# A change to a kernel

A Trainium2 kernel in raw Bass. Each change is traced through the code before it is run; then its result is given, and at the end why.

## The inputs

From the reference program:

~~~python
kernel_name = 'mk_gnn_preln_d2_gnn_r64_388e84'
~~~

The reference program's inputs, by name, type and shape:

~~~text
x: float32 [50000, 256]
src: int32 [12500]
dst: int32 [12500]
edge_attr_64: float32 [12500, 64]
edge_weight: float32 [12500]
L0_gnn_ln_g: float32 [256]
L0_gnn_ln_b: float32 [256]
L0_gnn_Wq: float32 [256, 256]
L0_gnn_bq: float32 [256]
L0_gnn_Wk: float32 [256, 256]
L0_gnn_bk: float32 [256]
L0_gnn_Wv: float32 [256, 256]
L0_gnn_bv: float32 [256]
L0_gnn_Wo: float32 [256, 256]
L0_gnn_bo: float32 [256]
L0_gnn_Wdk: float32 [256, 64]
L0_gnn_bdk: float32 [256]
L0_gnn_Wdv: float32 [256, 64]
L0_gnn_bdv: float32 [256]
L1_gnn_W: float32 [256, 256]
L1_gnn_b: float32 [256]
L1_gnn_W1: float32 [256, 256]
L1_gnn_b1: float32 [256]
L1_gnn_W2: float32 [256, 256]
L1_gnn_b2: float32 [256]
~~~

## The kernel

This version passes the check below. Parts that the changes do not touch are left out, as marked.

~~~python
from contextlib import ExitStack
import concourse.bass as bass
from concourse import mybir
P = 128
D = 256
R = 64
N = 50000
E = 12500
KC = D // P
EC = -(-E // P)
ET = E - (EC - 1) * P
G = 4
GN = G * P
NG = -(-N // GN)
GT = (N - (NG - 1) * GN) // G
COLS = NG * G
ROWS = NG * GN
assert ROWS - N >= P
MESSAGE_STEPS = 7
QUAD_STEPS = 2
NODE_STEPS = 11
EP = EC // 2
Q = 4
NQ = -(-EC // Q)
SPARE = ROWS - N
AHEAD = 5
FILLS_FIRST = 64
FILLS_STEP = 8
CUTOFF = 5.0
EPS = 1e-5
PI = 3.14159265358979
# ... lines 32 to 35 left out
ALU = mybir.AluOpType
ACT = mybir.ActivationFunctionType
class Step:
    def __init__(self, off, reg=None, unroll=1):
        self.off, self.reg, self.unroll = off, reg, unroll
    def back(self, n):
        return Step(self.off - n, self.reg, self.unroll)
    def within(self, count):
        return self.reg is not None or 0 <= self.off < count
    def past(self, n):
        return self.reg is not None or self.off >= n
    def value(self, add=0, times=1):
        if self.reg is None:
            return (self.off + add) * times
        return self.reg * (self.unroll * times) + (self.off + add) * times
    def slot(self, ring):
        return self.off % ring
    def pair(self):
        return self.off // 2 % 2
    def turns(self, ring, times=16, add=1):
        if self.reg is None:
            return times * (self.off // ring + add)
        return self.reg * (times * (self.unroll // ring)) + times * (self.off // ring + add)
def run_steps(eng, count, depth, unroll, warm, body, start=0, head=None):
    first = -(-(depth + warm) // unroll)
    last = (count - 1) // unroll
    for s in range(start, first * unroll):
        body(Step(s))
    if head is not None:
        eng.addr_align(256, offset=head, max_nops=0)
    with eng.Fori(first, last) as reg:
        for u in range(unroll):
            body(Step(u, reg, unroll))
    for s in range(last * unroll, count + depth):
        body(Step(s))
def build(nc, x, src, dst, edge_attr, edge_weight, ln_g, ln_b, Wq, bq, Wk, bk, Wv, bv, Wo, bo,
          Wdk, bdk, Wdv, bdv, W, b, W1, b1, W2, b2, out):
    ctx = ExitStack()
    with ctx:
        def sb(name, shape, dt=F32):
            return ctx.enter_context(nc.sbuf_tensor(name, shape, dt))
        def ring(name, n, shape, dt=F32):
            return [sb(f"{name}{i}", shape, dt) for i in range(n)]
        def sem(name):
            return ctx.enter_context(nc.semaphore(name))
        def sems(name, n):
            return [sem(f"{name}_{i}") for i in range(n)]
        sums0 = nc.dram_tensor("sums0_dram", (ROWS + P, D), F32).ap()
        sums1 = nc.dram_tensor("sums1_dram", (N + Q * SPARE, D), F32).ap()
        keys = nc.dram_tensor("keys_dram", (EC * P,), F32).ap()
        bank = ctx.enter_context(nc.psum_tensor("bank", [P, 8, 512], F32))
        identity = sb("identity", [P, P])
        earlier = sb("earlier", [P, Q * P])
        before, lower = earlier[:, (Q - 2) * P:], earlier[:, (Q - 1) * P:]
        ones = sb("ones", [P, P])
        minus_half = sb("minus_half", [P, 2 * G])
        half_pi = sb("half_pi", [P, 1])
        kept = sb("kept", [P, EC, D])
        room = kept[:, :, :].rearrange("p c d -> p (c d)")
        early, late = [0], [0]
        def place(taken, shape, dt=F32):
# ... lines 97 to 111 left out
        def temp(shape, dt=F32):
            return place(early, shape, dt)
# ... lines 114 to 134 left out
        ew_f = sb("ew_f", [P, EC])
        node_i = sb("node_i", [P, EC, 2], I32)
        e_key = temp([EC, P], I32)
        e_keyf = temp([EC, P])
# ... lines 139 to 174 left out
        CG = ring("cg_", 3, [P, G, 2 * D])
# ... lines 176 to 178 left out
        XS = [CG[1][:, i // 2, i % 2 * D:(i % 2 + 1) * D] for i in range(4)]
# ... lines 180 to 186 left out
        VE = ring("ve_", 2, [P, 4, 2, 1])
        RS = ring("rs_", 2, [P, 3, 2, 1])
        nbz = ring("nbz_", 2, [P, 2, 2])
        zT = ring("zT_", 2, [P, 2 * KC, P])
        DS = ring("ds_", 2, [P, 2 * D])
        KD = ring("kd_", 2, [P, D])
# ... lines 193 to 197 left out
        EQ = [ring(f"eq{i}_", 2, [P, (i + 1) * P]) for i in range(2)]
        MSG = ring("msg_", 2, [P, D])
        ST = ring("stt_", 2, [P, 2, KC, P])
        UB4 = sb("ub4", [P, 4, D])
        UB = [UB4[:, i, :] for i in range(4)]
# ... lines 203 to 207 left out
        (m_st1, m_mv1, m_nm1, m_ve1, m_h, m_st2, m_mv2, m_ve, m_rs, m_nb, m_z, m_keep, m_T, m_zT, m_D, m_kv, m_q,
         m_ds, m_kd, m_at, m_sa, m_aa, m_eq, m_cnt, m_fst, m_idx, m_msg, m_S, m_ST, m_U, m_UB) = [
            sem("m_" + n) for n in ("st1 mv1 nm1 ve1 h st2 mv2 ve rs nb z keep T zT D kv q ds kd at sa aa eq cnt fst "
                                    "idx msg S ST U UB").split()]
        m_sc = sem("m_sc")
        C0 = [CG[1][:, 2 * i:2 * i + 2, :].rearrange("p a d -> p (a d)").rearrange("p (c d) -> p c d", d=D)
              for i in range(2)]
        H1e = [CG[2][:, 2 * i:2 * i + 2, :].rearrange("p a d -> p (a d)").rearrange("p (c d) -> p c d", d=D)
# ... lines 216 to 222 left out
        EN = [[KD[q] if i == 1 else sb(f"en{i}_{q}", [P, (i + 1) * P]) for i in range(Q)] for q in range(2)]
        sidx2 = ring("sidx2_", 4, [P, Q], I32)
        row_k = ring("row_k_", 2, [P, Q * P])
        HT = [z[:, :, :].rearrange("p a d -> p (a d)") for z in Z2]
# ... lines 227 to 232 left out
        UB2 = [[UB4[:, 0:2, :], UB4[:, 2:4, :]],
               [t[:, :, :, :].rearrange("p i c e -> p (i c e)").rearrange("p (i d) -> p i d", d=D) for t in ST]]
        n_row, n_key, n_c0, n_sc = sems("n_row", 2), sems("n_key", 2), sems("n_c0", 2), sem("n_sc")
        (n_x1, n_st, n_mv, n_ve, n_rs, n_nb, n_h, n_cnt, n_en, n_fst, n_idx, n_U, n_UB, n_ht, n_look,
         n_sel, n_norm, n_root, n_turn) = [
            sem("n_" + n) for n in "x1 st mv ve rs nb h cnt en fst idx U UB ht look sel norm root turn".split()]
        def part(width):
            return place(late, [P, width])
        X = [part(G * D) for _ in range(4)]
        X1 = [part(G * D) for _ in range(8)]
        H = [part(G * D) for _ in range(2)]
        H1 = [part(G * D) for _ in range(2)]
        AG = [part(G * D) for _ in range(2)]
        hT = [part(KC * GN) for _ in range(2)]
        rT = [part(KC * GN) for _ in range(2)]
        ROOMS = -(-late[0] // D)
        assert ROOMS <= Q * (NQ - 2)
        rooms = [t[:, 2 * i:2 * i + 2, :].rearrange("p a d -> p (a d)") for t in CG for i in range(2)]
        OUT = rooms[0:2]
# ... lines 252 to 260 left out
        def pass_on(eng, *waits):
            for s, v in waits:
                eng.wait_ge(s, v)
            if not all(isinstance(v, int) for _, v in waits):
                eng.sem_inc(s_pass)
        def group(t, k, parts=P):
            return t[bass.ds(k.value(0, GN), parts * G), :].rearrange("(p j) d -> p (j d)", j=G)
        def parts_of(k):
            return GT if k.reg is None and k.off == NG - 1 else P
        def chunks(k):
            return EC - Q * (NQ - 1) if k.reg is None and k.off == NQ - 1 else Q
        def quad(t, k, *i):
            return t[(slice(None), bass.ds(k.value(0, Q), chunks(k)), *i)]
        def last_quads(messages2, nodes):
            for i in range(AHEAD):
                if i == 0:
                    messages2(Step(NQ))
                if i == 2:
                    messages2(Step(NQ + 1))
                nodes(Step(i))
        block = ctx.enter_context(nc.Block())
        @block.sync
        def _(sp):
            sp.wait_ge(s_zero, 1)
            full = (EC - 1) * P
            for i, t in enumerate((src, dst, edge_weight)):
                to = e_rows[:, i, :] if t.dtype == F32 else e_rows[:, i, :].bitcast(I32)
                sp.dma_start(to[0:EC - 1, :], t[0:full].rearrange("(c p) -> c p", p=P)).then_inc(s_rows, 16)
                sp.dma_start(to[EC - 1:EC, 0:ET], t[full:E].rearrange("(c p) -> c p", c=1)).then_inc(s_rows, 16)
            sp.wait_ge(s_zero, 2)
            for r in range(G):
# ... lines 292 to 310 left out
            for i in range(FILLS_FIRST):
                sp.dma_start(group(sums0, Step(i)), rows_b).then_inc(s_fill, 16)
            sp.dma_start(sums0[ROWS:ROWS + P, :], rows_b[:, 0:D]).then_inc(s_fill, 16)
            sp.wait_ge(s_key, 1)
            sp.dma_start(keys.rearrange("(c p) -> c p", p=P), e_keyf[:, :]).then_inc(s_keys, 16)
            for i in range(1, Q):
                sp.dma_start(sums1[N + i * SPARE:N + i * SPARE + P, :], rows_0[:, 0:D]).then_inc(s_fill1, 16)
            LATER = 4
            def load_edges(s):
                k = s
                q = k.slot(2)
                if k.within(EP):
                    wide = E - (EP - 1) * 2 * P if k.reg is None and k.off == EP - 1 else 2 * P
                    if k.past(2):
                        pass_on(sp, (m_D, k.value(-1, 2)))
                    sp.dma_start(aT[q][0:R, 0:wide], edge_attr[:, bass.ds(k.value(0, 2 * P), wide)]
                                 ).then_inc(m_attr[q], 16)
                    if k.past(2):
                        pass_on(sp, (m_eq, k.value(-1)))
                    sp.dma_start(row_d[q][:, 0:wide],
                                 dst[bass.ds(k.value(0, 2 * P), wide)].rearrange("(a e) -> a e", a=1)
                                 .broadcast_to([P, wide])).then_inc(m_row[q], 16)
                k = s.back(LATER)
                if k.within(EP):
                    for i in range(2):
                        sp.dma_start(sums1[bass.ds(k.value(0, 2 * GN) + i * GN, GN), :]
                                     .rearrange("(p j) d -> p (j d)", j=G), rows_0).then_inc(s_fill1, 16)
            assert NG == EC == 2 * EP
            run_steps(sp, EP, LATER, 2, 2, load_edges)
            def load_src(s):
                k = s
                if k.within(NQ):
                    wide = chunks(k) * P
                    if k.past(2):
                        pass_on(sp, (n_ht, k.value(-1)))
                    elif not k.past(1):
                        sp.wait_ge(s_keys, 16)
                    sp.dma_start(row_k[k.slot(2)][:, 0:wide],
                                 keys[bass.ds(k.value(0, Q * P), wide)].rearrange("(a e) -> a e", a=1)
                                 .broadcast_to([P, wide])).then_inc(n_key[k.slot(2)], 16)
                    if k.past(2):
                        pass_on(sp, (n_en, k.value(-1)))
                    rows = E - (NQ - 1) * Q * P if k.reg is None and k.off == NQ - 1 else Q * P
                    sp.dma_start(row_s[k.slot(2)][:, 0:rows],
                                 src[bass.ds(k.value(0, Q * P), rows)].rearrange("(a e) -> a e", a=1)
                                 .broadcast_to([P, rows])).then_inc(n_row[k.slot(2)], 16)
            run_steps(sp, NQ, 0, 4, 4, load_src)
            sp.wait_ge(n_h, ROOMS // Q)
            STORE = NODE_STEPS + 1
            def nodes(s):
                k = s
                if k.within(NG):
                    if k.past(4):
                        pass_on(sp, (g_xh, k.value(-3)))
                    sp.dma_start(X[k.slot(4)][0:parts_of(k), :], group(x, k, parts_of(k))
                                 ).then_inc(g_x[k.slot(4)], 16)
                k = s.back(5)
                if k.within(NG):
                    if not k.past(1):
                        sp.wait_ge(n_sc, 16 * EC)
                    if k.past(4):
                        pass_on(sp, (g_ag, k.value(-3)))
                    sp.dma_start(S1[k.slot(4)][0:parts_of(k), :], group(sums1, k, parts_of(k))
                                 ).then_inc(g_s1[k.slot(4)], 16)
                k = s.back(STORE)
                if k.within(NG):
                    pass_on(sp, (g_fin, k.value(1)))
                    sp.dma_start(group(out, k, parts_of(k)), OUT[k.slot(2)][0:parts_of(k), :]
                                 ).then_inc(g_out[k.slot(2)], 16)
            run_steps(sp, NG, STORE + 1, 8, 4, nodes)
            for q in range(2):
                sp.wait_ge(g_out[q], 16 * ((NG - q + 1) // 2))
        @block.gpsimd
        def _(pool):
            c = [0]
            def link(ins):
                c[0] += 1
                ins.then_inc(s_const, 1)
                pool.wait_ge(s_const, c[0])
            link(pool.memset(ones[:, :], 1.0))
            link(pool.memset(earlier[:, 0:(Q - 1) * P], 1.0))
            link(pool.affine_select(out=identity[:, :], in_=ones[:, :], compare_op=ALU.is_equal, fill=0.0,
                                    base=0, pattern=[[-1, P]], channel_multiplier=1))
            link(pool.affine_select(out=lower, in_=ones[:, :], compare_op=ALU.is_gt, fill=0.0,
                                    base=0, pattern=[[-1, P]], channel_multiplier=1))
            link(pool.iota(edge_no[:, :], [[P, EC]], base=0, channel_multiplier=1))
            link(pool.iota(iota_i[:, :], [[1, COLS]], base=0, channel_multiplier=0))
            link(pool.iota(dump_i[:, :], [[SPARE, Q]], base=N, channel_multiplier=1))
            link(pool.memset(minus_half[:, :], -0.5))
            last_node = pool.to_reg(N - 1)
            last_row = pool.to_reg(ROWS + P - 1)
            last_row1 = pool.to_reg(N + Q * SPARE - 1)
            def inv_sqrt(var, to, ready, done, k):
                width = var.shape[1]
                pool.wait_ge(ready, k.value(1))
                pool.tensor_tensor(to, var, minus_half[:, 0:width].rearrange("p (a b) -> p a b", b=1),
                                   ALU.pow).then_inc(done, 1)
            def scatter_add(sums, idx, rows, bound, done):
                pool.indirect_dma_start(sums, bass.IndirectOffsetOnAxis(idx, 0), rows, None,
                                        bounds_check=bound, compute_op=ALU.add).then_inc(done, 16)
            def gather(to, table, idx, bound, done):
                pool.indirect_dma_start(to, None, table, bass.IndirectOffsetOnAxis(idx, 0), bounds_check=bound,
                                        oob_is_err=True).then_inc(done, 16)
            def gather_x(p):
                if p >= 2:
                    pool.wait_ge(m_h, p - 1)
                for k in (2 * p, 2 * p + 1):
                    gather(XS[k % 4], x, node_i[:, k, 1:2], last_node, m_x[p % 2])
                    gather(kept[:, k, :], x, node_i[:, k, 0:1], last_node, m_x[p % 2])
            def messages(p):
                if p < EP:
                    gather_x(p)
                k = p - 7
                if 0 <= k < EP:
                    pool.wait_ge(m_UB, k + 1)
                    pool.wait_ge(m_idx, k + 1)
                    if k >= 1:
                        pool.wait_ge(m_sc, 32 * k)
                    else:
                        pool.wait_ge(s_fill, 16 * (NG + 1))
                    for i in range(2):
                        scatter_add(sums0, sidx[:, 2 * k + i:2 * k + i + 1], UB[2 * (k % 2) + i], last_row, m_sc)
                k = p - 2
                if 0 <= k < EP:
                    if k >= 2:
                        pool.wait_ge(m_keep, k - 1)
                        pool.wait_ge(m_z, 2 * k - 2)
                    pool.wait_ge(m_ve, k + 1)
                    pool.tensor_tensor(RS[k % 2][:, :, :, :].rearrange("p a b c -> p (a b) c"),
                                       VE[k % 2][:, 1:4, :, :].rearrange("p a b c -> p (a b) c"),
                                       minus_half[:, 0:6].rearrange("p (a b) -> p a b", b=1), ALU.pow).then_inc(m_rs, 1)
            pool.wait_ge(m_ib, 1)
            for p in range(EP + MESSAGE_STEPS):
                messages(p)
            pool.wait_ge(m_sc, 16 * EC)
            def messages2(s):
                p = s.off
                if p < NQ:
                    if p >= 2:
                        pool.wait_ge(n_x1, p - 1)
                    for i in range(chunks(Step(p))):
                        gather(C0[p % 2][:, i, :], sums0, node_i[:, Q * p + i, 0:1], last_row, n_c0[p % 2])
                k = p - 2
                if 0 <= k < NQ:
                    pool.wait_ge(n_UB, k + 1)
                    pool.wait_ge(n_idx, k + 1)
                    if k >= 1:
                        pool.wait_ge(n_sc, 16 * Q * k)
                    else:
                        pool.wait_ge(s_fill1, 16 * (NG + Q - 1))
                    for i in range(chunks(Step(k))):
                        scatter_add(sums1, sidx2[k % 4][:, i:i + 1], UB2[k % 2][i // 2][:, i % 2, :], last_row1, n_sc)
            for p in range(NQ):
                messages2(Step(p))
            def nodes(s):
                k = s.back(2)
                if k.within(NG):
                    pass_on(pool, (g_h, k.value(1)))
                    if k.past(8):
                        pass_on(pool, (g_fin, k.value(-7)))
                    pool.tensor_tensor(X1[k.slot(8)], X[k.slot(4)], H[k.slot(2)], ALU.add).then_inc(g_xh, 1)
                    pass_on(pool, (g_xh, k.value(1)))
                    pool.dma_start(X1[k.slot(8)][0:parts_of(k), :], group(sums0, k, parts_of(k)),
                                   accum_op=ALU.add).then_inc(g_s0[k.slot(4)], 16)
                k = s
                if k.within(NG + 4):
                    if k.reg is None and k.off > NG + 1:
                        pool.wait_ge(g_h1, k.value(-5))
                    inv_sqrt(b_ve[k.slot(2)][:, :, :], b_rs[k.slot(2)][:, :, :], g_ve, g_rs, k)
            last_quads(messages2, nodes)
            run_steps(pool, NG, NODE_STEPS, 8, 4, nodes, start=AHEAD)
        @block.vector
        def _(dve):
            c = [0]
            def link(ins):
                c[0] += 1
                ins.then_inc(s_dve, 1)
                dve.wait_ge(s_dve, c[0])
            dve.memset(e_rows[:, :, :], 0.0).then_inc(s_zero, 1)
            dve.memset(fill_0, 0.0).then_inc(s_zero, 1)
            link(dve.memset(half_pi[:, :], PI / 2))
            link(dve.memset(first_row[:, :], 0.0))
            link(dve.memset(first_row[0:1, :], 1.0))
            dve.wait_ge(s_const, 8)
            link(dve.tensor_copy(iota_c[:, :], iota_i[:, :]))
            link(dve.tensor_copy(iota_p[:, :], iota_i[:, 0:P]))
            link(dve.tensor_copy(dump_f[:, :], dump_i[:, :]))
            link(dve.tensor_scalar(valid[:, :], edge_no[:, :], float(E), None, ALU.is_lt))
            for i in range(2):
                link(dve.memset(aT[i][R:R + 1, :], 1.0))
                link(dve.memset(Z2[i][:, :, 0:1], 1.0))
                link(dve.memset(row_d[i][:, :], 0))
                link(dve.memset(row_s[i][:, :], 0))
            dve.wait_ge(s_rows, 96)
            dve.tensor_copy(e_rowf[:, :, :], e_rows[:, 0:2, :].bitcast(I32)).then_inc(s_endsf, 1)
            link(dve.tensor_scalar(e_key[:, :], e_rows[:, 1, :].bitcast(I32), 2, P - 1, ALU.logical_shift_right,
                                   ALU.bitwise_and))
            dve.tensor_copy(e_keyf[:, :], e_key[:, :]).then_inc(s_key, 1)
            link(dve.tensor_scalar(part_f[:, :], dump_f[:, 0:1], float(-N), None, ALU.add))
            dve.wait_ge(s_pre_pe, 1)
            for i, t in enumerate((src_f, dst_f, ew_f)):
                link(dve.tensor_copy(t[:, :], bank[:, 0, i * P:i * P + EC]))
            link(dve.tensor_copy(node_i[:, :, 0], dst_f[:, :]))
            link(dve.tensor_copy(node_i[:, :, 1], src_f[:, :]))
            link(dve.tensor_scalar(key_i[:, :, :], node_i[:, :, :], 2, P - 1, ALU.logical_shift_right,
                                   ALU.bitwise_and))
            link(dve.tensor_copy(pkey[:, :, :], key_i[:, :, :]))
            link(dve.tensor_scalar(key_i[:, :, :], node_i[:, :, :], 9, 2, ALU.logical_shift_right,
                                   ALU.logical_shift_left))
            link(dve.tensor_scalar(key_j[:, :, :], node_i[:, :, :], G - 1, None, ALU.bitwise_and))
            link(dve.tensor_tensor(ckey[:, :, :], key_i[:, :, :], key_j[:, :, :], ALU.add))
            for i in range(2):
                link(dve.tensor_scalar(off_d[:, :].rearrange("p (c a) -> p c a", a=2)[:, :, i],
                                       dst_f[:, :].rearrange("p (c a) -> p c a", a=2)[:, :, i],
                                       dump_f[:, i:i + 1], None, ALU.subtract))
            for i in range(Q):
                link(dve.tensor_scalar(off_s[:, i:EC:Q], src_f[:, i:EC:Q], dump_f[:, i:i + 1], None, ALU.subtract))
            for t in (off_d, off_s):
                link(dve.tensor_tensor(t[:, :], t[:, :], valid[:, :], ALU.mult))
            link(dve.tensor_scalar(away[:, :], valid[:, :], -1000.0, 1000.0, ALU.mult, ALU.add))
            link(dve.tensor_tensor(pkey[:, :, 1], pkey[:, :, 1], away[:, :], ALU.add))
            dve.sem_inc(m_ib)
            link(dve.tensor_copy(ew_low[0][:, :], ew_f[:, :]))
            link(dve.tensor_copy(ew_part[:, :, 0], ew_low[0][:, :]))
            link(dve.tensor_tensor(ew_part[:, :, 2], ew_f[:, :], ew_part[:, :, 0], ALU.subtract))
            link(dve.tensor_copy(ew_low[1][:, :], ew_part[:, :, 2]))
            link(dve.tensor_copy(ew_part[:, :, 1], ew_low[1][:, :]))
            link(dve.tensor_tensor(ew_part[:, :, 2], ew_part[:, :, 2], ew_part[:, :, 1], ALU.subtract))
            link(dve.tensor_scalar(away[:, :], ew_f[:, :], -1.0, None, ALU.mult))
            link(dve.tensor_tensor(away[:, :], away[:, :], ew_f[:, :], ALU.max))
            link(dve.tensor_scalar(cut[:, :], away[:, :], PI / CUTOFF, None, ALU.mult))
            link(dve.tensor_scalar(turns_i[:, :], cut[:, :], 0.5 / PI, None, ALU.mult))
            link(dve.tensor_copy(away[:, :], turns_i[:, :]))
            link(dve.scalar_tensor_tensor(cut[:, :], away[:, :], -2 * PI, cut[:, :], ALU.mult, ALU.add))
            link(dve.tensor_scalar(away[:, :], cut[:, :], -1.0, None, ALU.mult))
            link(dve.tensor_tensor(cut[:, :], cut[:, :], away[:, :], ALU.max))
            link(dve.tensor_scalar(away[:, :], cut[:, :], -1.0, 2 * PI, ALU.mult, ALU.add))
            link(dve.tensor_tensor(cut[:, :], cut[:, :], away[:, :], ALU.min))
            dve.tensor_scalar(cut[:, :], cut[:, :], 0.0, PI, ALU.max, ALU.min).then_inc(s_cos, 1)
            dve.wait_ge(s_cos, 2)
            link(dve.tensor_scalar(cut[:, :], cut[:, :], 0.5, 0.5, ALU.mult, ALU.add))
            link(dve.tensor_scalar(away[:, :], ew_f[:, :], CUTOFF, None, ALU.is_lt))
            link(dve.tensor_tensor(cut[:, :], cut[:, :], away[:, :], ALU.mult))
            link(dve.tensor_tensor(cut[:, :], cut[:, :], valid[:, :], ALU.mult))
            def col(t, k, i=None):
                if i is not None:
                    return t[:, bass.ds(k.value(0), 1), i]
                at0 = t[:, bass.ds(k.value(0), 1)]
                return at0 if len(t.shape) == 2 else at0.rearrange("p a b -> p (a b)")
            def hot(s):
                k = s
                q = k.slot(4)
                if k.past(4):
                    dve.wait_ge(s_hotmm, k.value(-3))
                dve.tensor_scalar(hot_p[q][:, 0, :], iota_p[:, :], col(pkey, k, 1), None, ALU.is_equal)
                dve.tensor_copy(ew_now[q][:, :], ew_part[:, bass.ds(k.value(0), 1), :]
                                .rearrange("p a b -> p (a b)")).then_inc(s_hot, 1)
                dve.tensor_scalar(hot_c[q][:, :], iota_c[:, :], col(ckey, k, 1), None, ALU.is_equal)
                dve.tensor_scalar(hot_p[q][:, 1, :], iota_p[:, :], col(pkey, k, 1), col(ew_part, k, 0),
                                  ALU.is_equal, ALU.mult).then_inc(s_hot, 1)
# ... lines 571 to 587 left out
            def pair_of(t, k, *i):
                return t[(slice(None), bass.ds(k.value(0, 2), 2), *i)]
            def weights():
                dve.wait_ge(s_pre_pe, 8)
                for i, w in enumerate((0, 512)):
                    wide = min(512, 3 * D - w)
                    for c in range(KC):
                        link(dve.tensor_tensor(qkv_w[:, c, w:w + wide], qkv_w[:, c, w:w + wide], bank[:, i, 0:wide],
                                               ALU.subtract))
                link(dve.tensor_tensor(qkv_w[0:1, 0, 0:2 * D], rows[:, 0:2 * D], bank[0:1, 4, :], ALU.add))
                dve.tensor_tensor(qkv_w[0:1, 0, 2 * D:3 * D], rows[:, 2 * D:3 * D], bank[0:1, 5, 0:D],
                                  ALU.add).then_inc(s_ready, 1)
            def messages(s):
# ... lines 601 to 603 left out
                if a.within(EP):
# ... lines 605 to 608 left out
                    for i in range(2):
                        ins = dve.bn_stats(st1[q][:, 1, i, :], kept[:, bass.ds(a.value(0, 2) + i, 1), :]
                                           .rearrange("p a d -> p (a d)"))
                    ins.then_inc(m_st1, 1)
                def key(i):
                    q = m.slot(2)
                    dve.wait_ge(m_kv, m.value(0, 2) + i + 1)
                    dve.wait_ge(m_ds, m.value(0, 2) + i + 1)
                    dve.tensor_tensor(KD[i][:, :], bank[:, 2 + i, 0:D], DS[i][:, 0:D], ALU.mult).then_inc(m_kd, 1)
                def attend(i):
                    dve.wait_ge(m_q, m.value(0, 2) + i + 1)
                    dve.wait_ge(m_kd, m.value(0, 2) + i + 1)
                    dve.tensor_tensor_reduce(junk[i][:, :], bank[:, 4 + 3 * i, 0:D], KD[i][:, :], 1.0, 0.0,
                                             ALU.mult, ALU.add, at[m.slot(2)][:, i:i + 1]).then_inc(m_at, 1)
# ... lines 623 to 647 left out
                        dve.wait_ge(m_rs, a.value(-1))
                    dve.tensor_scalar(VE[q][:, 0:2, :, 0], mv1[q][:, :, :, 1], EPS, None, ALU.add).then_inc(m_ve1, 1)
                if z.within(EP):
                    for i in range(2):
                        row = kept[:, bass.ds(z.value(0, 2) + i, 1), :].rearrange("p a d -> p (a d)")
                        ins = dve.scalar_tensor_tensor(row, G2[2 * z.slot(2) + i][:, 1, :],
                                                       RS[z.slot(2)][:, 0, i, :], row, ALU.mult, ALU.add)
                    ins.then_inc(m_keep, 1)
                if m.within(EP):
                    q = m.slot(2)
                    dve.wait_ge(m_row[q], m.turns(2))
                    if m.past(2):
                        dve.wait_ge(m_S, m.value(-1))
                    for i in range(2):
                        ins = dve.tensor_scalar(EQ[i][q][:, :], row_d[q][:, 0:(i + 1) * P],
                                                dst_f[:, bass.ds(m.value(0, 2) + i, 1)], None, ALU.is_equal)
                    ins.then_inc(m_eq, 1)
                if g.within(EP):
                    q = g.slot(2)
                    dve.wait_ge(m_h, g.value(1))
                    for e in range(2):
                        for i in range(2):
                            ins = dve.bn_stats(st2[q][:, e, i, :], G2[2 * q + i][:, e, :])
                    ins.then_inc(m_st2, 1)
                if m.within(EP):
                    q = m.slot(2)
                    dve.wait_ge(m_eq, m.value(1))
                    dve.tensor_tensor_reduce(junk_e[0][:, 0:P], EQ[0][q][:, :], lower, 1.0, 0.0, ALU.mult, ALU.add,
                                             cnt[q][:, 0:1])
                    dve.tensor_tensor_reduce(junk_e[1][:, :], EQ[1][q][:, :], before, 1.0, 0.0, ALU.mult, ALU.add,
                                             cnt[q][:, 1:2]).then_inc(m_cnt, 1)
                    key(1)
                if g.within(EP):
                    q = g.slot(2)
                    pass_on(dve, (m_st2, g.value(1)))
                    for e in range(2):
                        for i in range(2):
                            ins = dve.bn_aggr(mv2[q][:, e, i, :], st2[q][:, e, i, :])
                    ins.then_inc(m_mv2, 1)
                if m.within(EP):
                    attend(1)
                    q = m.slot(2)
                    dve.wait_ge(m_cnt, m.value(1))
                    dve.scalar_tensor_tensor(fst[q][:, :], cnt[q][:, :], 0.5, pair_of(off_d, m), ALU.is_lt,
                                             ALU.mult).then_inc(m_fst, 1)
                if g.within(EP):
                    q = g.slot(2)
                    dve.wait_ge(m_mv2, g.value(1))
                    dve.wait_ge(m_ve1, g.value(1))
                    dve.scalar_tensor_tensor(VE[q][:, 2:4, :, 0], VE[q][:, 0:2, :, 0], EPS, mv2[q][:, :, :, 1],
                                             ALU.mult, ALU.add).then_inc(m_ve, 1)
                if m.within(EP):
                    q = m.slot(2)
                    dve.wait_ge(m_fst, m.value(1))
                    dve.tensor_tensor(pair_of(sidx, m), fst[q][:, :], dump_f[:, 0:2], ALU.add).then_inc(m_idx, 1)
                    dve.wait_ge(m_sa, m.value(1))
                    dve.tensor_tensor(aa[q][:, :], sa[q][:, :], pair_of(cut, m), ALU.mult).then_inc(m_aa, 1)
                    dve.wait_ge(m_aa, m.value(1))
                    if m.past(1):
                        dve.wait_ge(m_S, m.value(0))
                    for i in range(2):
                        dve.scalar_tensor_tensor(MSG[i][:, :], bank[:, 2 + i, D:2 * D], aa[q][:, i:i + 1],
                                                 DS[i][:, D:2 * D], ALU.mult, ALU.mult).then_inc(m_msg, 1)
            run_steps(dve, EP, MESSAGE_STEPS, 2, 2, messages)
            dve.wait_ge(m_keep, EP)
            dve.wait_ge(s_fill, 16 * (NG + 1))
            dve.wait_ge(s_fill1, 16 * (NG + Q - 1))
            for done, n in ((m_T, EC), (m_q, EC), (m_at, EC), (m_msg, EC)):
                dve.wait_ge(done, n)
            def messages2(s):
                k, a = s, s.back(1)
                q = a.slot(2)
                if a.within(NQ):
                    dve.wait_ge(n_look, a.value(1))
                    for i in range(chunks(a)):
                        ins = dve.scalar_tensor_tensor(
                            picked[i], iota_c[:, :], ckey[:, bass.ds(a.value(0, Q) + i, 1), 0],
                            bank[:, 2 + i, 0:COLS], ALU.is_equal, ALU.mult,
                            accum_out=found[:, bass.ds(a.value(0, Q) + i, 1)])
                    ins.then_inc(n_sel, 1)
                if k.within(NQ):
                    wide = chunks(k) * P
                    dve.wait_ge(n_key[k.slot(2)], k.turns(2))
                    if k.past(2):
                        dve.wait_ge(n_look, k.value(-1))
                    dve.tensor_scalar(HT[k.slot(2)][:, 0:wide], row_k[k.slot(2)][:, 0:wide], part_f[:, 0:1], None,
                                      ALU.is_equal).then_inc(n_ht, 1)
                if a.within(NQ):
                    n = chunks(a)
                    dve.wait_ge(n_row[q], a.turns(2))
                    for i in range(n):
                        ins = dve.scalar_tensor_tensor(
                            counted[i][:, 0:(i + 1) * P], row_s[q][:, 0:(i + 1) * P],
                            src_f[:, bass.ds(a.value(0, Q) + i, 1)], earlier[:, (Q - 1 - i) * P:], ALU.is_equal,
                            ALU.mult, accum_out=cnt2[q][:, i:i + 1])
                    ins.then_inc(n_cnt, 1)
                    if a.reg is None and a.off == NQ - 1:
                        dve.wait_ge(n_c0[q], 16 * Q * (a.off // 2) + 16 * n)
                    else:
                        dve.wait_ge(n_c0[q], a.turns(2, 16 * Q))
                    dve.tensor_tensor(quad(kept, a, slice(None)), quad(kept, a, slice(None)), C0[q][:, 0:n, :],
                                      ALU.add).then_inc(n_x1, 1)
                    dve.wait_ge(n_sel, a.value(1))
                    dve.tensor_tensor(quad(norm, a), quad(found, a), quad(ew_f, a), ALU.mult).then_inc(n_norm, 1)
                    pass_on(dve, (n_x1, a.value(1)))
                    for i in range(n):
                        ins = dve.bn_stats(st[q][:, i, :], kept[:, bass.ds(a.value(0, Q) + i, 1), :]
                                           .rearrange("p a d -> p (a d)"))
                    ins.then_inc(n_st, 1)
                    dve.wait_ge(n_cnt, a.value(1))
                    dve.scalar_tensor_tensor(fst2[q][:, 0:n], cnt2[q][:, 0:n], 0.5, quad(off_s, a), ALU.is_lt,
                                             ALU.mult).then_inc(n_fst, 1)
                    pass_on(dve, (n_st, a.value(1)))
                    for i in range(n):
                        ins = dve.bn_aggr(mv[q][:, i, :], st[q][:, i, :])
                    ins.then_inc(n_mv, 1)
                    dve.wait_ge(n_fst, a.value(1))
                    if a.past(4):
                        dve.wait_ge(n_sc, a.value(-3, 16 * Q))
                    dve.tensor_tensor(sidx2[a.slot(4)][:, 0:n], fst2[q][:, 0:n], dump_f[:, 0:n], ALU.add
                                      ).then_inc(n_idx, 1)
                    dve.wait_ge(n_mv, a.value(1))
                    dve.tensor_scalar(ve[q][:, 0:n, :], mv[q][:, 0:n, 1:2], EPS, None, ALU.add).then_inc(n_ve, 1)
                    dve.wait_ge(n_norm, a.value(1))
                    if a.past(2):
                        dve.wait_ge(n_U, a.value(-1))
                    for i in range(n):
                        ins = dve.tensor_scalar(EN[q][i][:, :], row_s[q][:, 0:(i + 1) * P],
                                                src_f[:, bass.ds(a.value(0, Q) + i, 1)],
                                                norm[:, bass.ds(a.value(0, Q) + i, 1)], ALU.is_equal, ALU.mult)
                    ins.then_inc(n_en, 1)
                    dve.wait_ge(n_root, a.value(1))
                    turn_q, rs_q, ve_q = sq[q][:, 0:n, :], rs[q][:, 0:n, :], ve[q][:, 0:n, :]
                    dve.reciprocal(inv[q][:, 0:n, :], roots[q][:, 0:n, :]).then_inc(n_turn, 1)
                    dve.wait_ge(n_turn, a.value(1, 4) - 3)
                    dve.tensor_tensor(turn_q, inv[q][:, 0:n, :], inv[q][:, 0:n, :], ALU.mult).then_inc(n_turn, 1)
                    dve.wait_ge(n_turn, a.value(1, 4) - 2)
                    dve.tensor_tensor(turn_q, turn_q, ve_q, ALU.mult).then_inc(n_turn, 1)
                    dve.wait_ge(n_turn, a.value(1, 4) - 1)
                    dve.tensor_scalar(turn_q, turn_q, -0.5, 1.5, ALU.mult, ALU.add).then_inc(n_turn, 1)
                    dve.wait_ge(n_turn, a.value(1, 4))
                    dve.tensor_tensor(rs_q, inv[q][:, 0:n, :], turn_q, ALU.mult).then_inc(n_rs, 1)
                    dve.wait_ge(n_rs, a.value(1))
                    dve.scalar_tensor_tensor(nb[q][:, 0:n, :], mv[q][:, 0:n, 0:1], -1.0, rs[q][:, 0:n, :], ALU.mult,
                                             ALU.mult).then_inc(n_nb, 1)
            run_steps(dve, NQ, 0, 4, 4, messages2)
            for i in range(2):
                link(dve.memset(b_mv[i][:, :, :], 0.0))
            def nodes(s):
                a, v, r, t = s, s.back(1), s.back(5), s.back(4)
                z = v.slot(2)
                if v.within(NG + 4):
                    dve.wait_ge(g_rs, v.value(1))
                    if r.within(NG):
                        dve.tensor_tensor(b_rs[z][:, G:2 * G, 0], b_rs[z][:, G:2 * G, 0],
                                          dinv2[:, bass.ds(r.value(0, G), G)], ALU.mult).then_inc(g_rsd, 1)
                        dve.wait_ge(g_rsd, r.value(1))
                    dve.scalar_tensor_tensor(b_nb[z][:, :, :], b_mv[z][:, :, 0:1], -1.0, b_rs[z][:, :, :],
                                             ALU.mult, ALU.mult).then_inc(g_nb, 1)
                k = s.back(10)
                if k.within(NG):
                    dve.wait_ge(g_m2, k.value(1))
                    if k.past(2):
                        dve.wait_ge(g_out[k.slot(2)], k.back(2).turns(2))
                    to = 4 + 2 * k.slot(2)
                    dve.tensor_tensor(OUT[k.slot(2)], X1[k.slot(8)],
                                      bank[:, to:to + 2, :].rearrange("p a b -> p (a b)"), ALU.add).then_inc(g_fin, 1)
                if a.within(NG):
                    dve.wait_ge(g_x[a.slot(4)], a.turns(4))
                    for j in range(G):
                        ins = dve.bn_stats(b_st[a.slot(2)][:, j, :], X[a.slot(4)][:, j * D:(j + 1) * D])
                if t.within(NG):
                    dve.wait_ge(g_s0[t.slot(4)], t.turns(4))
                    for j in range(G):
                        ins = dve.bn_stats(b_st[a.slot(2)][:, G + j, :], X1[t.slot(8)][:, j * D:(j + 1) * D])
                if a.within(NG + 4):
                    ins.then_inc(g_st, 1)
                    pass_on(dve, (g_st, a.value(1)))
                    for j in list(range(G)) * a.within(NG) + list(range(G, 2 * G)) * t.within(NG):
                        ins = dve.bn_aggr(b_mv[a.slot(2)][:, j, :], b_st[a.slot(2)][:, j, :])
                    ins.then_inc(g_mv, 1)
                    dve.wait_ge(g_mv, a.value(1))
                    dve.tensor_scalar(b_ve[a.slot(2)][:, :, :], b_mv[a.slot(2)][:, :, 1:2], EPS, None,
                                      ALU.add).then_inc(g_ve, 1)
                k = s.back(6)
                if k.within(NG):
                    dve.wait_ge(g_h1, k.value(1))
                    if k.past(2):
                        dve.wait_ge(g_T, k.value(-1))
                    dve.wait_ge(g_s1[k.slot(4)], k.turns(4))
                    for j in range(G):
                        at0 = slice(j * D, (j + 1) * D)
                        ins = dve.scalar_tensor_tensor(AG[k.slot(2)][:, at0], S1[k.slot(4)][:, at0],
                                                       dinv[:, bass.ds(k.value(0, G) + j, 1)],
                                                       H1[k.slot(2)][:, at0], ALU.mult, ALU.add)
                    ins.then_inc(g_ag, 1)
            last_quads(messages2, nodes)
            run_steps(dve, NG, NODE_STEPS, 8, 4, nodes, start=AHEAD, head=0)
        @block.scalar
        def _(act):
            act.wait_ge(s_cos, 1)
            act.wait_ge(s_dve, 1)
# ... lines 850 to 862 left out
            def hot(s):
                q = s.slot(4)
                act.wait_ge(s_hot, s.value(0, 2) + 1)
                if s.past(4):
                    act.wait_ge(s_hotmm, s.value(-3))
                for i in (1, 2):
                    ins = act.activation(hot_p[q][:, 1 + i, :], hot_p[q][:, 0, :], ACT.Copy,
                                         scale=ew_now[q][:, i:i + 1])
                ins.then_inc(s_hotw, 1)
# ... lines 872 to 874 left out
            def messages(s):
                if s.reg is None and s.off >= 2:
                    at0 = FILLS_FIRST + FILLS_STEP * (s.off - 2)
                    for i in range(at0, min(at0 + FILLS_STEP, NG)):
                        act.wait_ge(m_nm1, s.off - 1)
                        act.dma_start(group(sums0, Step(i)), rows_b).then_inc(s_fill, 16)
                def turned(i):
                    k = s.back(4)
                    act.wait_ge(m_T, k.value(0, 2) + i + 1)
                    if k.past(1):
                        act.wait_ge(m_q, k.value(-1, 2) + i + 1)
                    act.activation(zT[i][:, :, :].rearrange("p a e -> p (a e)"), bank[:, 0, :],
                                   ACT.Copy).then_inc(m_zT, 1)
# ... lines 888 to 896 left out
                def silu_d(i):
                    k = s.back(4)
                    act.wait_ge(m_D, k.value(0, 2) + i + 1)
                    if k.past(1):
                        act.wait_ge(m_msg, k.value(-1, 2) + i + 1)
                    act.activation(DS[i][:, :], bank[:, 1, :], ACT.Silu).then_inc(m_ds, 1)
                if s.back(4).within(EP):
                    silu_d(0)
                def scaled(i):
                    k = s.back(3)
                    q = k.slot(2)
                    act.wait_ge(m_nb, k.value(1))
                    if k.past(1):
                        act.wait_ge(m_T, k.value(-1, 2) + i + 1)
                    for e in range(2):
                        ins = act.activation(Z2[i][:, e, 1:D], G2[2 * q + i][:, e, 1:D], ACT.Identity,
                                             bias=nbz[q][:, e, i:i + 1], scale=RS[q][:, 1 + e, i, :])
                    ins.then_inc(m_z, 1)
# ... lines 915 to 922 left out
                if k.within(EP):
# ... lines 924 to 928 left out
                    for i in range(2):
                        act.activation(G2[2 * q + i][:, 0, :], XS[2 * q + i], ACT.Relu, bias=nm1[q][:, 0, i:i + 1])
                        ins = act.activation(G2[2 * q + i][:, 1, :], kept[:, bass.ds(k.value(0, 2) + i, 1), :]
                                             .rearrange("p a d -> p (a d)"), ACT.Relu, bias=nm1[q][:, 1, i:i + 1])
                    ins.then_inc(m_h, 1)
# ... lines 934 to 947 left out
            def messages2(s):
                a = s.back(1)
                q, n = a.slot(2), chunks(a)
                if a.within(NQ):
                    act.wait_ge(n_ve, a.value(1))
                    if a.past(2):
                        act.wait_ge(n_rs, a.value(-1))
                    act.activation(roots[q][:, 0:n, :], ve[q][:, 0:n, :], ACT.Sqrt).then_inc(n_root, 1)
                    act.wait_ge(n_nb, a.value(1))
                    if a.past(2):
                        act.wait_ge(n_U, a.value(-1))
                    for i in range(n):
                        ins = act.activation(H1e[q][:, i, :], kept[:, bass.ds(a.value(0, Q) + i, 1), :]
                                             .rearrange("p a d -> p (a d)"), ACT.Relu, bias=nb[q][:, i, :],
                                             scale=rs[q][:, i, :])
                    ins.then_inc(n_h, 1)
                    act.wait_ge(n_U, a.value(1))
                    if a.past(2):
                        act.wait_ge(n_sc, a.value(-1, 16 * Q))
                    for i in range(n // 2):
                        ins = act.activation(UB2[q][i].rearrange("p i d -> p (i d)"), bank[:, 6 * q + i, :], ACT.Copy)
                    ins.then_inc(n_UB, 1)
            run_steps(act, NQ, 0, 4, 4, messages2)
            def nodes(s):
# ... lines 972 to 1006 left out
                if k.within(NG):
# ... lines 1008 to 1010 left out
                    else:
                        act.wait_ge(g_fin, k.value(-1))
                    to = 4 + 2 * k.slot(2)
                    act.activation(bank[:, to:to + 2, :].rearrange("p a b -> p (a b)"), b2_rows[:, :],
                                   ACT.Copy).then_inc(g_seed, 1)
            last_quads(messages2, nodes)
            run_steps(act, NG, NODE_STEPS, 8, 4, nodes, start=AHEAD)
        @block.tensor
        def _(pe):
# ... lines 1020 to 1026 left out
            pe.wait_ge(s_ldw, 16 * 18)
            def turned(to, w):
                for k in range(KC):
                    for o in range(KC):
                        ins = pe.transpose(bank[:, to, k * D + o * P:k * D + (o + 1) * P],
                                           w[:, o, k * P:(k + 1) * P], identity[:, :])
                ins.then_inc(s_pre_pe, 1)
# ... lines 1034 to 1042 left out
            def hot(s):
                k = s
                q = k.slot(4)
                first, last = k.reg is None and k.off == 0, k.reg is None and k.off == EC - 1
                for i in range(3):
                    pe.wait_ge(*((s_hot, k.value(1, 2)) if i == 0 else (s_hotw, k.value(1))))
                    ins = pe.matmul(bank[:, 2, 0:COLS], hot_p[q][:, 1 + i, :], hot_c[q][:, :],
                                    start=first and i == 0, stop=last and i == 2)
                ins.then_inc(s_hotmm, 1)
# ... lines 1052 to 1077 left out
                def turn(k, i):
                    pe.wait_ge(m_z, k.value(0, 2) + i + 1)
                    if i or k.past(1):
                        pe.wait_ge(m_zT, k.value(0, 2) + i)
                    for e in range(2):
                        for c in range(KC):
                            ins = pe.transpose(bank[:, 0, (e * KC + c) * P:(e * KC + c + 1) * P],
                                               Z2[i][:, e, c * P:(c + 1) * P], identity[:, :])
                    ins.then_inc(m_T, 1)
# ... lines 1087 to 1139 left out
            def messages2(s):
                k, a = s, s.back(1)
                if k.within(NQ):
                    if not k.past(1):
                        for done, n in ((m_msg, EC), (m_at, EC), (m_ST, EP), (m_zT, EC), (m_ds, EC), (m_UB, EP)):
                            pe.wait_ge(done, n)
                    pe.wait_ge(n_ht, k.value(1))
                    if k.past(1):
                        pe.wait_ge(n_sel, k.value(0))
                    for i in range(chunks(k)):
                        ins = pe.matmul(bank[:, 2 + i, 0:COLS], HT[k.slot(2)][:, i * P:(i + 1) * P], dinv[:, :],
                                        start=True, stop=True)
                    ins.then_inc(n_look, 1)
                if a.within(NQ):
                    q, n = a.slot(2), chunks(a)
                    pe.wait_ge(n_en, a.value(1))
                    pe.wait_ge(n_h, a.value(1))
                    if a.past(2):
                        pe.wait_ge(n_UB, a.value(-1))
                    for to in range(n):
                        for i in range(to, n):
                            ins = pe.matmul(bank[:, 6 * q + to // 2, (to % 2) * D:(to % 2 + 1) * D],
                                            EN[q][i][:, to * P:(to + 1) * P], H1e[q][:, i, :], start=(i == to),
                                            stop=(i == n - 1))
                    ins.then_inc(n_U, 1)
            run_steps(pe, NQ, 0, 4, 4, messages2)
            def open_banks():
                for done, n in ((n_UB, NQ), (n_sel, NQ)):
                    pe.wait_ge(done, n)
                for to in range(4, 8):
                    ins = pe.matmul(bank[:, to, :], identity[:, :], w01[:, :, :].rearrange("p k d -> p (k d)"),
                                    start=True, stop=True)
                ins.then_inc(g_bits, 1)
            def nodes(s):
# ... lines 1174 to 1197 left out
                if k.within(NG):
                    pe.wait_ge(g_rT, k.value(1))
                    pe.wait_ge(g_seed, k.value(1))
                    for j in range(G):
                        to = bank[:, 4 + 2 * k.slot(2) + j // 2, (j % 2) * D:(j % 2 + 1) * D]
                        for c in range(KC):
                            ins = pe.matmul(to, rT[k.slot(2)][:, c * GN + j * P:c * GN + (j + 1) * P], w2_sb[:, c, :],
                                            start=False, stop=(c == KC - 1), skip_group_check=True)
                    ins.then_inc(g_m2, 1)
            last_quads(messages2, nodes)
            run_steps(pe, NG, NODE_STEPS, 8, 4, nodes, start=AHEAD)
_INS = ['x', 'src', 'dst', 'edge_attr_64', 'edge_weight', 'L0_gnn_ln_g', 'L0_gnn_ln_b', 'L0_gnn_Wq', 'L0_gnn_bq',
        'L0_gnn_Wk', 'L0_gnn_bk', 'L0_gnn_Wv', 'L0_gnn_bv', 'L0_gnn_Wo', 'L0_gnn_bo', 'L0_gnn_Wdk', 'L0_gnn_bdk',
        'L0_gnn_Wdv', 'L0_gnn_bdv', 'L1_gnn_W', 'L1_gnn_b', 'L1_gnn_W1', 'L1_gnn_b1', 'L1_gnn_W2', 'L1_gnn_b2']
def kernel(**inputs):
# ... lines 1213 to 1217 left out
    for name in _INS:
        a = np.ascontiguousarray(inputs[name].T if name == 'edge_attr_64' else inputs[name])
        arrays[f"in_{name}_dram"] = a
        args.append(nc.dram_tensor(f"in_{name}_dram", a.shape, mybir.dt.from_np(a.dtype), kind="ExternalInput").ap())
    args.append(nc.dram_tensor("out_0_dram", (N, D), F32, kind="ExternalOutput").ap())
# ... lines 1223 to 1226 left out
~~~

## The check

Each version is built for the chip and then run in the instruction-level simulator with its race detector on. The run must end, and the outputs must be finite and agree with the reference within bounds. A version can fail by a data race, a semaphore race, a deadlock, NaN or inf, wrong values, a read of memory that it has not written, or a refusal by the build. The simulator fills memory that was never written with NaN and refuses most reads of bytes that still belong to an earlier tile.

## Change 1, to the kernel above

~~~diff
--- before.py
+++ after.py
@@ -408,6 +408,9 @@
             def scatter_add(sums, idx, rows, bound, done):
                 pool.indirect_dma_start(sums, bass.IndirectOffsetOnAxis(idx, 0), rows, None,
                                         bounds_check=bound, compute_op=ALU.add).then_inc(done, 16)
+            def gather_add(to, table, idx, bound, done):
+                pool.indirect_dma_start(to, None, table, bass.IndirectOffsetOnAxis(idx, 0), bounds_check=bound,
+                                        compute_op=ALU.add).then_inc(done, 16)
             def gather(to, table, idx, bound, done):
                 pool.indirect_dma_start(to, None, table, bass.IndirectOffsetOnAxis(idx, 0), bounds_check=bound,
                                         oob_is_err=True).then_inc(done, 16)
@@ -446,10 +449,8 @@
             def messages2(s):
                 p = s.off
                 if p < NQ:
-                    if p >= 2:
-                        pool.wait_ge(n_x1, p - 1)
                     for i in range(chunks(Step(p))):
-                        gather(C0[p % 2][:, i, :], sums0, node_i[:, Q * p + i, 0:1], last_row, n_c0[p % 2])
+                        gather_add(kept[:, Q * p + i, :], sums0, node_i[:, Q * p + i, 0:1], last_row, n_c0[p % 2])
                 k = p - 2
                 if 0 <= k < NQ:
                     pool.wait_ge(n_UB, k + 1)
@@ -745,8 +746,7 @@
                         dve.wait_ge(n_c0[q], 16 * Q * (a.off // 2) + 16 * n)
                     else:
                         dve.wait_ge(n_c0[q], a.turns(2, 16 * Q))
-                    dve.tensor_tensor(quad(kept, a, slice(None)), quad(kept, a, slice(None)), C0[q][:, 0:n, :],
-                                      ALU.add).then_inc(n_x1, 1)
+                    dve.sem_inc(n_x1)
                     dve.wait_ge(n_sel, a.value(1))
                     dve.tensor_tensor(quad(norm, a), quad(found, a), quad(ew_f, a), ALU.mult).then_inc(n_norm, 1)
                     pass_on(dve, (n_x1, a.value(1)))
~~~

### Trace

1. The diff, in order.
 - Pool gains `gather_add(to, table, idx, bound, done)`, an indirect DMA with `compute_op=ALU.add` and no `oob_is_err`.
 - Pool `messages2` loses `if p >= 2: pool.wait_ge(n_x1, p - 1)`. Its gathers now go into `kept[:, Q * p + i, :]` instead of `C0[p % 2]`; table `sums0`, index `node_i[..., 0:1]`, bound `last_row` and semaphore `n_c0[p % 2]` stay.
 - DVE `messages2` replaces the `tensor_tensor` add of `kept` and `C0`, which incremented `n_x1`, by `dve.sem_inc(n_x1)`.

2. Sizes: EC = 98, EP = 49, Q = 4, NQ = 25, and `chunks` of the last quad is 2. NG = 98.

3. Is the operand legal? The source is DRAM, the destination SBUF, the issuer Pool. The Trainium skill ties per-element accumulate during DMA to the GpSimd path. The code already accumulates from DRAM into SBUF at `pool.dma_start(X1..., accum_op=ALU.add)`. The destination is [128, 256] fp32, the old gather's shape. Each kept column is named once, so the rule against two accumulates on the same bytes is not met. A node repeated in the index only repeats a source row. Legality raises nothing.

4. Is `kept` finished before Pool adds to it? DVE writes it in `messages` with `m_keep`. At k = 48 Pool waited `m_keep` >= 47, so pairs 0 to 46 are done. Quads 0, 1 and 2 use pairs 0 to 5. At p = 3 Pool has passed `n_UB` >= 1, which follows DVE's `dve.wait_ge(m_keep, EP)` through the quad 0 work, so pairs 47 and 48 in the last quad are covered. ACT's read of `kept` for `m_h` precedes `m_keep`, since G2 from that activation feeds the keep instruction.

5. Are the values the same? Before: kept + C0, where C0 held the `sums0` row. Now the DMA adds that row into kept. `pool.wait_ge(m_sc, 16 * EC)` finishes the scatters into `sums0` first. Equal, provided all the bytes have landed when read.

6. Does `dve.sem_inc(n_x1)` signal too early? It follows the wait on `n_c0[q]` on the same queue, and no DVE write of kept is left for it to announce. So readiness of kept rests wholly on the `n_c0` wait. `bn_stats` reads after `n_x1`, and ACT reads after `n_nb`, both downstream.

7. What did the removed wait hold? It carried two things: reuse of `C0[p % 2]`, now moot, and order on `n_c0[p % 2]`. Before, quad p's gathers waited for `n_x1` >= p - 1, that is, for DVE to have passed its `n_c0` wait for quad p - 2. Which line replaces that? In `messages2(p)` the gathers come before the k = p - 2 block, whose waits `n_UB` and `n_idx` are >= p - 1. The latest earlier wait is from p - 1: `n_UB` >= p - 2, quads 0 to p - 3 done. Quad p - 2 is not covered.

8. First trips. p = 0: four gathers on `n_c0[0]`, total 64. p = 1: four on `n_c0[1]`. p = 2: no wait at all stands before four more on `n_c0[0]`, possible total 128. DVE for quad 0 waits `a.turns(2, 64)` = 64 on `n_c0[0]`. Increments of quads 0 and 2 can both be in flight and both feed that count.

9. Middle trip, p = 10: Pool has passed `n_UB` >= 8, so quads 0 to 7 are done. It issues onto `n_c0[0]` while DVE may still be waiting for quad 8 at 64 * 5 = 320; quad 10 raises the count towards 384. The same overlap recurs on every trip. The last one, p = 24, adds 32 towards 800, and the total 12 * 64 + 32 agrees with the final wait, so no hang.

10. Does the single Pool queue order the increments? The Trainium skill's DMA page says the semaphore counts up to 16 engines that finish independently. It describes exactly this hazard: two DMAs in flight on one semaphore let a wait pass on the later one's early completions. Nothing orders DMAs across the engines. Consequence: `bn_stats` could read kept while the quad 0 accumulate is still writing, a data race that follows from the semaphore one.

11. Remaining places. Reuse of kept as `late` rooms: ROOMS is partly out of sight in `place`, but `n_h` at `ROOMS // Q` follows the adds of those quads. `C0` is now written by nobody and read by nobody.

12. Weighing: no hang, legal operands, right arithmetic. The fault is the wait on `n_c0[q]`, which increments of quads p and p + 2 can both meet, from p = 2 on. The data race on kept is its consequence. Forecast: the check stops on a semaphore race.

Verdict before the run: it fails with a semaphore race (chance of passing: 10 in 100).

### Result

The version failed with a semaphore race.

~~~text
SemaphoreRace: DVE (I-3257) waits for semaphore $165 n_c0_0 >= 64, which can be met by Pool (I-1421) (incremented it to 16), Pool (I-1422) (incremented it to 32), Pool (I-1423) (incremented it to 48), Pool (I-1424) (incremented it to 64) and also by Pool (I-1429) (incremented it to 80), Pool (I-1430) (incremented it to 96), Pool (I-1431) (incremented it to 112), Pool (I-1432) (incremented it to 128): on hardware the wait may pass after either.
~~~

## Trying a fix

Steps 7, 8 and 12 found this: DVE's wait for `n_c0_0` >= 64 counts Pool's quad 0 gathers, I-1421 to I-1424, yet quad 2's, I-1429 to I-1432, can also meet it. Restoring the removed `n_x1` wait orders both slots' later increments after DVE's wait.

~~~diff
--- before.py
+++ after.py
@@ -450,4 +450,6 @@
                 p = s.off
                 if p < NQ:
+                    if p >= 2:
+                        pool.wait_ge(n_x1, p - 1)
                     for i in range(chunks(Step(p))):
                         gather_add(kept[:, Q * p + i, :], sums0, node_i[:, Q * p + i, 0:1], last_row, n_c0[p % 2])
~~~

Before quad p is issued, `n_x1` >= p - 1 shows that DVE passed its `n_c0` wait for quad p - 2, for either slot. `dve.sem_inc(n_x1)` still supplies NQ increments, and quad p - 2 needs no gather of quad p, so no deadlock is expected. The accumulating gather stays. The remaining risk is a fault of its operands or of the reused `kept` space that the race hid; the orders recounted in steps 4 and 11 make it small. Chance of passing: 88 in 100.

The patched version passed the check.

The run confirms that the two restored lines remove the race on both slots of `n_c0` and that no further fault shows in the simulator; the patched version was not run on a chip. The patch cures the fault and keeps the accumulating gathers. It gives up the overlap in which quad p's gathers could be issued before DVE passed its wait for quad p - 2. It is not the only place to mend: gathers placed after the k = p - 2 block would follow its `n_UB` >= p - 1, which covers quad p - 2 (not run).

## Why change 1 failed

The deciding rule is in the message and on the Trainium skill's DMA page: up to 16 engines of a DMA finish independently, so two DMAs in flight on one semaphore can let a wait pass early. Before the change, `pool.wait_ge(n_x1, p - 1)` protected these lines, since `n_x1` rises only after DVE's `n_c0` wait.

That page reports stale data on trn2 in one test program, so a chip can give wrong values: `bn_stats` may read `kept` before quad 0's addition has landed (not run).

The trace in hindsight. The forecast was right, and by the right cause. Step 7 decided it: the removed wait also ordered reuse of `n_c0[p % 2]`, and the latest remaining wait covers only quads 0 to p - 3.

Step 4, "pairs 47 and 48 in the last quad": pair 47 is columns 94 and 95, in quad 23; only pair 48, columns 96 and 97, is in the last quad, 24. Both quads are issued after p = 3, so the order found there stands. Step 8, "no wait at all stands before four more": `pool.wait_ge(m_sc, 16 * EC)` stands before p = 0; what is absent is a wait between quad 0's and quad 2's gathers. Step 9, "recurs on every trip": it holds for p = 2 to 24, not for p = 0 and 1. Step 12, "quads p and p + 2 can both meet, from p = 2 on": in that naming the fault starts at p = 0, since the message reports quads 0 and 2; p = 2 is the trip that issues the second group.

The data race of step 10 was not reported; the patched version lacks it, since DVE's wait for quad p - 2 can then be met only by increments of quads up to p - 2. Its pass also settles legality and values in the simulator. Step 11 rested partly on left-out lines, as it said.

To carry over. When a buffer-reuse wait is removed, check whether it also ordered a later trip's increments of a shared semaphore. Each such increment must still come after the consumer's wait for the earlier trip, or after the increments that this wait counts.
